# A change to a kernel

A Trainium2 kernel in Tile. Each change is traced through the code before it is run; then its result is given, and at the end why.

## The inputs

From the reference program:

~~~python
kernel_name = 'mk_conv_attn_hybrid_d2_conv_nhwc256_362c03'
~~~

The reference program's inputs, by name, type and shape:

~~~text
x: float32 [1, 64, 64, 256]
L0_conv_W1: float32 [256, 256, 1, 1]
L0_conv_W3: float32 [256, 256, 3, 3]
L0_conv_W5: float32 [256, 256, 5, 5]
L0_conv_Wdw: float32 [768, 1, 3, 3]
L0_conv_Wproj: float32 [256, 256, 1, 1]
L0_conv_temperature: float32 [8, 1, 1]
L1_attn_in_proj_w: float32 [2, 1024, 256]
L1_attn_conv_w: float32 [2, 512, 4]
L1_attn_conv_b: float32 [2, 512]
L1_attn_x_proj_w: float32 [2, 48, 512]
L1_attn_dt_proj_w: float32 [2, 512, 16]
L1_attn_dt_proj_b: float32 [2, 512]
L1_attn_A_log: float32 [2, 512, 16]
L1_attn_Dp: float32 [2, 512]
L1_attn_out_proj_w: float32 [2, 256, 512]
L1_attn_ln_g: float32 [256]
L1_attn_ln_b: float32 [256]
L1_attn_w1: float32 [512, 256]
L1_attn_b1: float32 [512]
L1_attn_w2: float32 [256, 512]
L1_attn_b2: float32 [256]
L1_ffn_Wr: float32 [256, 8]
L1_ffn_br: float32 [8]
L1_ffn_W1: float32 [8, 256, 512]
L1_ffn_b1: float32 [8, 512]
L1_ffn_W2: float32 [8, 512, 256]
L1_ffn_b2: float32 [8, 256]
L1_ffn_gamma: float32 [256]
L1_ffn_beta: float32 [256]
~~~

## The kernel

This version passes the check below. Parts that the changes do not touch are left out, as marked.

~~~python
from contextlib import ExitStack
import concourse.bass as bass
import concourse.tile as tile
from concourse import mybir
from concourse._compat import with_exitstack
from concourse.masks import make_identity
FP = mybir.dt.float32
BF = mybir.dt.bfloat16
I32 = mybir.dt.int32
U32 = mybir.dt.uint32
AF = mybir.ActivationFunctionType
ALU = mybir.AluOpType
# ... lines 13 to 15 left out
P = 128
# ... lines 17 to 19 left out
CT = C // P
N = 512
NCH = NT // N
NB = NT // P
ROWS = N // W
NE = 8
# ... lines 26 to 28 left out
ET = DI // P
DS = 16
# ... lines 31 to 47 left out
    for _ in range(n):
# ... lines 49 to 54 left out
class Ctx:
    def __init__(self, tc, pool, rows, small):
        nc = self.nc = tc.nc
        self.rows = rows
# ... lines 59 to 61 left out
        self.ident = pool.tile([P, P], FP, name="ident")
# ... lines 63 to 74 left out
def layer_norm(cx, pool, new_psum, src, dst, mul=None, rest=0, centred=False, halves=False):
    nc = cx.nc
    xc = src
    def summed(x):
        if halves:
            both = pool.tile([P, N], FP, name="ln_both", tag="ln_rstd", bufs=1)
            nc.vector.tensor_tensor(both, x[:, 0, :], x[:, 1, :], ALU.add)
            yield "PE"
        ps = new_psum()
        if halves:
            nc.tensor.matmul(ps, cx.mean_mat, both, start=True, stop=True)
        else:
            for t in range(CT):
                nc.tensor.matmul(ps, cx.mean_mat, x[:, t, :], start=t == 0, stop=t == CT - 1)
        return ps
    if not centred:
        ps = yield from summed(src)
        yield "DVE"
        xc = pool.tile([P, CT, N], FP, name="ln_xc", tag="ln_xc", bufs=1)
        nc.vector.tensor_tensor(xc, src, ps[:, None, :].to_broadcast([P, CT, N]), ALU.subtract)
    yield "ACT"
    nc.scalar.activation(dst, xc, AF.Square)
    yield "PE"
    ps = yield from summed(dst)
    yield "ACT"
    rstd = pool.tile([P, N], FP, name="ln_rstd", tag="ln_rstd", bufs=1)
    nc.scalar.activation(rstd[0:1, :], ps[0:1, :], AF.Identity, bias=cx.eps[0:1, :])
    row = cx.rows.tile([1, N], FP, name="ln_row", tag="ln_row", bufs=2)
    nc.sync.dma_start(out=row, in_=rstd[0:1, :])
    few = pool.tile([P, N // P], FP, name="ln_few", tag="ln_few", bufs=1)
    nc.sync.dma_start(out=few, in_=row.rearrange("o (p j) -> (o p) j", p=P))
    for at in range(1 + rest):
        yield "POOL" if at == rest else "DMA"
    nc.gpsimd.tensor_tensor(few, few, cx.minus_half, ALU.pow)
    inv = cx.rows.tile([1, N], FP, name="ln_inv", tag="ln_inv", bufs=2)
    nc.sync.dma_start(out=inv.rearrange("o (p j) -> (o p) j", p=P), in_=few)
    nc.sync.dma_start(out=rstd, in_=inv.to_broadcast([P, N]))
    for at in range(1 + rest):
        yield "POOL" if at == rest else "DMA"
    (mul or nc.vector).tensor_tensor(dst, xc, rstd[:, None, :].to_broadcast([P, CT, N]), ALU.mult)
    yield "ACT"
def deviations(cx, few, ps, sq, cols=range(N // P)):
    nc, at = cx.nc, slice(cols[0], cols[-1] + 1)
# ... lines 118 to 124 left out
def spread(cx, ps, diag, few, cols=range(N // P)):
# ... lines 126 to 129 left out
    at = slice(P * cols[0], P * cols[-1] + P)
    cx.nc.tensor.matmul(ps[:, at], cx.mean_mat, diag[:, at], start=True, stop=True)
def conv_phase(cx, xT, w1, w3, w5, temp, qd, kd, vd, uk, uv):
    nc, tc = cx.nc, cx.tc
    HR = 32
    LAG = 24
    TX = W // 4
    with ExitStack() as ctx:
        one = ctx.enter_context(tc.tile_pool(name="a_one", bufs=1))
# ... lines 139 to 143 left out
        pms = ctx.enter_context(tc.tile_pool(name="a_pms", bufs=1, space=PSUM))
# ... lines 145 to 192 left out
            y = tp.tile([P, 4, 32], FP, name="py", tag="t")
            nc.vector.tensor_tensor(y, x, first_of[:, None, :].to_broadcast([P, 4, 32]), ALU.mult)
            ps = pms.tile([P, N], FP, name="ps", tag=f"ps{t}")
# ... lines 196 to 215 left out
        def weights(kind, co, dy, r):
# ... lines 217 to 233 left out
            for i in (3, 5) if kind == "v" else (3,):
                o, store = pair(i)
                w_ = w if i == 3 else w[::-1]
                if kind == "k":
                    madd(x, w_[2], 4.0, w_[0])
                    odd = w_[1]
                else:
# ... lines 241 to 243 left out
                    odd = y
# ... lines 245 to 335 left out
        at = {"load": 0, "job": 0, "used": 0}
# ... lines 337 to 410 left out
        def sides(pad, r0):
            rows = slice(0 if r0 > 1 else r0, r0 + HR)
# ... lines 413 to 472 left out
            ps = pms.tile([P, N], FP, name="ps", tag="ps0")
# ... lines 474 to 478 left out
        def norm_inverse(chunks, ps):
# ... lines 480 to 485 left out
            for j, (_, kind, t, _) in enumerate(chunks):
                back.append(pms.tile([P, N], FP, name="ps", tag=f"ps{j}"))
# ... lines 488 to 519 left out
        with tc.manual_schedule(engines=ORDERED):
# ... lines 521 to 534 left out
            ps = pms.tile([P, N], FP, name="ps", tag="ps0")
# ... lines 536 to 542 left out
            ps = pms.tile([P, N], FP, name="ps", tag="ps1")
# ... lines 544 to 567 left out
            first = inputs("k", 0)
# ... lines 569 to 651 left out
class Early:
    def __init__(self, cx, pool, w_in, w_x, w_dt):
        nc = self.nc = cx.nc
        self.cx, self.pool = cx, pool
# ... lines 656 to 671 left out
    def stage(self, ud, pair):
        nc, cx = self.nc, self.cx
# ... lines 674 to 689 left out
        for h in range(0, ET, 2):
# ... lines 691 to 698 left out
            for v in range(2):
                nc.scalar.activation(
                    xp[:, h + v, 0:N], ps[:, v, :], AF.Identity, bias=cx.col("convb0", h + v)
                )
            yield
def diagonals(cx, tp, d):
    for j in range(ET * 4):
        cx.nc.vector.tensor_scalar(tp[:, j, :], cx.ident, cx.col(f"convw{d}", j), None, ALU.mult)
# ... lines 707 to 710 left out
def attention_phase(cx, early, xT, wproj, qd, kd, vd, x1d, ud):
    nc, tc = cx.nc, cx.tc
    with ExitStack() as ctx:
        one = ctx.enter_context(tc.tile_pool(name="b_one", bufs=1))
        qp = ctx.enter_context(tc.tile_pool(name="b_q", bufs=2))
        ep = ctx.enter_context(tc.tile_pool(name="b_e", bufs=10))
        sp = ctx.enter_context(tc.tile_pool(name="b_s", bufs=4))
        sm = ctx.enter_context(tc.tile_pool(name="b_sm", bufs=1))
        wp = ctx.enter_context(tc.tile_pool(name="b_w", bufs=4))
        op = ctx.enter_context(tc.tile_pool(name="b_o", bufs=2))
        tl = ctx.enter_context(tc.tile_pool(name="b_tl", bufs=1))
# ... lines 722 to 725 left out
        wpj = tl.tile([P, CT, C], FP, name="wpj")
        ones = tl.tile([P, 32], FP, name="ones")
# ... lines 728 to 734 left out
        now, held = [0], [False]
        def bank(nm, odd):
            return pav.tile([P, N], FP, name=nm, tag=f"bank{(now[0] + odd) % 2}")
# ... lines 738 to 745 left out
        def project(c, oT):
            xr = tl.tile([P, CT, N], FP, name="xr", tag="xr")
            nc.sync.dma_start(out=xr, in_=xT[:, N * c : N * c + N].rearrange("(t p) n -> p t n", p=P))
            yield
            x1 = tl.tile([P, CT, N], FP, name="x1", tag="x1")
            for co in range(CT):
# ... lines 752 to 757 left out
                nc.vector.tensor_tensor(x1[:, co, :], xr[:, co, :], ps, ALU.add)
                yield
            nc.sync.dma_start(out=x1d[c], in_=x1)
            if c == NCH - 1:
                return
            u = tl.tile([P, CT, N], FP, name="u", tag="xr")
            yield from layer_norm(cx, tl, aside, x1, u, None, 1, halves=True)
            nc.sync.dma_start(out=ud[c], in_=u)
            yield
        def add(xs, ys, out=None, first=False):
            out = out or [(wp if first else sp).tile([P, 2, N], FP, name="s", tag="s") for _ in xs]
            for x, y, z in zip(xs, ys, out):
                nc.vector.tensor_tensor(z, x, y, ALU.add)
            return out
        def weigh(g, kb, es):
# ... lines 773 to 778 left out
            if kb == NB - 1:
                g.o = sm.tile([P, N], FP, name="o", tag="o")
                nc.scalar.copy(g.o, g.av)
        def gather(g, kb, ss):
            if kb == 7:
                g.sums = [ss]
            elif g.last and kb == NB - 1:
                g.sums.append(ss)
            else:
                for x, y in zip(g.sums[0], ss):
                    nc.gpsimd.dma_start(out=x, in_=y, accum_op=ALU.add)
        def sum_up(g):
            g.den = bank("den", 1)
            for h in range(4):
                for ss in g.sums:
                    nc.tensor.matmul(
                        g.den[32 * h : 32 * h + 32, :], ones, ss[h // 2][:, h % 2, :],
                        start=ss is g.sums[0], stop=ss is g.sums[-1],
# ... lines 797 to 801 left out
            else:
                turning.append(turn(g, rs))
        def turn(g, rs):
            nc.scalar.copy(rs, g.den)
            rows = cx.rows.tile([4, N], FP, name="den_rows", tag="den_rows", bufs=2)
            for h in range(4):
                nc.sync.dma_start(out=rows[h : h + 1, :], in_=rs[32 * h : 32 * h + 1, :])
            yield
            few = sm.tile([P, 4 * N // P], FP, name="den_few", tag="den_few")
            nc.sync.dma_start(out=few, in_=rows.rearrange("h (p j) -> (h p) j", j=4 * N // P))
            yield
            nc.vector.reciprocal(few, few)
            back = cx.rows.tile([4, N], FP, name="den_back", tag="den_back", bufs=2)
            nc.sync.dma_start(out=back.rearrange("h (p j) -> (h p) j", j=4 * N // P), in_=few)
# ... lines 816 to 818 left out
        def divide(g, rs):
            nc.vector.tensor_tensor(g.oT[:, g.t, :], g.o, rs, ALU.mult)
            if g.t == CT - 1 and not g.last:
                queue.append(project(g.c, g.oT))
# ... lines 823 to 828 left out
        for c in range(NCH):
# ... lines 830 to 833 left out
            for t in range(CT):
                g, sums = Group(c, t, oT), None
                for kb in range(NB):
# ... lines 837 to 844 left out
                    for i in range(2):
                        e = ep.tile([P, 2, N], FP, name="e", tag="e")
                        nc.scalar.activation(e, ps[i], AF.Exp)
                        es.append(e)
# ... lines 849 to 856 left out
                    if kb % 8 == 1:
                        sums = add(last[2], es, None, kb == 1)
                    elif kb % 8:
                        add(sums, es, sums)
                    if kb % 8 == 7:
                        gather(g, kb, sums)
# ... lines 863 to 865 left out
                    if turning and kb in (7, 9, 11, 18) and not step(turning[0]):
                        turning.pop(0)
                    if (c, t, kb) == (NCH - 2, 1, 12):
                        queue.append(early.stage(ud, pair))
                    if queue and (held[0] or kb % 2 and 6 < kb < 30):
                        held[0] = False
                        if not step(queue[0]):
                            queue.pop(0)
# ... lines 874 to 877 left out
def general_attention_phase(cx, xT, wproj, over, qs, qd, kd, vd, md, x1d, ud):
    nc, tc = cx.nc, cx.tc
    with tc.tile_pool(name="g_q", bufs=2) as pool:
# ... lines 881 to 885 left out
    with ExitStack() as ctx:
        one = ctx.enter_context(tc.tile_pool(name="g_one", bufs=1))
        kbp = ctx.enter_context(tc.tile_pool(name="g_kb", bufs=1))
        ep = ctx.enter_context(tc.tile_pool(name="g_e", bufs=4))
        sm = ctx.enter_context(tc.tile_pool(name="g_sm", bufs=2))
        tl = ctx.enter_context(tc.tile_pool(name="g_tl", bufs=1))
        psc = ctx.enter_context(tc.tile_pool(name="g_psc", bufs=2, space=PSUM))
        pav = ctx.enter_context(tc.tile_pool(name="g_pav", bufs=2, space=PSUM))
        pmx = ctx.enter_context(tc.tile_pool(name="g_pmx", bufs=1, space=PSUM))
# ... lines 895 to 912 left out
        def rows(p, h):
            r = 64 * (p % 2) + 32 * h
            return slice(r, r + 32)
        def load_pair(p):
            i = p % 2
            for h in range(2):
                nc.sync.dma_start(out=kz[i][64 * h : 64 * h + 32, :], in_=kd[p // 2][rows(p, h), :])
# ... lines 920 to 922 left out
        def maxima(p):
# ... lines 924 to 927 left out
            def load_q(c):
                for h in range(2):
                    nc.gpsimd.dma_start(
                        out=qb[c % 3][64 * h : 64 * h + 32, h, :], in_=qd[p // 2][rows(p, h), N * c : N * c + N]
# ... lines 932 to 949 left out
            nc.tensor.transpose(ps[0:64, 0, 0:P], nmx.rearrange("p h b -> p (h b)"), cx.ident)
# ... lines 951 to 954 left out
        def project(c):
            xr = tl.tile([P, CT, N], FP, name="xr", tag="xr")
# ... lines 957 to 966 left out
            x1 = tl.tile([P, CT, N], FP, name="x1", tag="x1")
            nc.vector.tensor_tensor(x1, xr, ps, ALU.add)
            nc.sync.dma_start(out=x1d[c], in_=x1)
            yield
            u = tl.tile([P, CT, N], FP, name="u", tag="u")
            yield from layer_norm(cx, tl, lambda: pmx.tile([P, 2, N], FP, name="mx", tag="mx")[:, 0, :], x1, u)
            nc.sync.dma_start(out=ud[c], in_=u)
            yield
        def load_qx(p, c):
            q_t = qx[c % 3]
            for h in range(2):
                nc.sync.dma_start(
                    out=q_t[64 * h : 64 * h + 32, h, :], in_=qd[p // 2][rows(p, h), N * c : N * c + N]
# ... lines 980 to 986 left out
        for p in range(4):
# ... lines 988 to 991 left out
            for c in range(NCH):
# ... lines 993 to 1017 left out
                for h in range(2):
                    nc.vector.reciprocal(rs[64 * h : 64 * h + 32, :], av[64 * h + 32 : 64 * h + 64, :])
                    nc.vector.tensor_tensor(
                        oT[rows(p, h), p // 2, N * c : N * c + N],
# ... lines 1022 to 1027 left out
def mamba_phase(cx, early, w_in, w_x, w_out, w1, w2, x1d, ud, bcd, dtd, x2d, u2d, usum):
    nc, tc = cx.nc, cx.tc
    with ExitStack() as ctx:
        one = ctx.enter_context(tc.tile_pool(name="c_one", bufs=1))
        pr = ctx.enter_context(tc.tile_pool(name="c_pr", bufs=2))
        sp = ctx.enter_context(tc.tile_pool(name="c_sp", bufs=1))
        bcp = ctx.enter_context(tc.tile_pool(name="c_bc", bufs=5))
        dtp = ctx.enter_context(tc.tile_pool(name="c_dt", bufs=3))
        up = ctx.enter_context(tc.tile_pool(name="c_u", bufs=3))
        hp = ctx.enter_context(tc.tile_pool(name="c_h", bufs=4))
        ip = ctx.enter_context(tc.tile_pool(name="c_i", bufs=2))
        tl = ctx.enter_context(tc.tile_pool(name="c_tl", bufs=1))
        pda = ctx.enter_context(tc.tile_pool(name="c_pda", bufs=2, space=PSUM))
        py = ctx.enter_context(tc.tile_pool(name="c_py", bufs=1, space=PSUM))
        pmm = ctx.enter_context(tc.tile_pool(name="c_pmm", bufs=2, space=PSUM))
# ... lines 1043 to 1046 left out
        odd = one.tile([P, 2], FP, name="odd")
        nc.vector.tensor_reduce(odd, cx.ident.rearrange("p (a b) -> p b a", b=2), AX.X, ALU.add)
        nc.vector.tensor_scalar(odd[:, 1:2], odd[:, 1:2], 1e33, None, ALU.mult)
        nc.vector.memset(odd[:, 0:1], 0.0)
        for d in range(2):
# ... lines 1052 to 1054 left out
            ):
                if d == 0 and have is not None:
                    lst.append(have)
                    continue
                t_ = one.tile(shape, FP, name=f"{nm}{d}")
                nc.sync.dma_start(out=t_, in_=src[d])
                lst.append(t_)
            aneg.append(one.tile([P, ET * DS], FP, name=f"aneg{d}"))
            halo.append(halos[:, d])
            st = one.tile([P, DI // 32, SQ], FP, name=f"state{d}")
            nc.vector.memset(st, 0.0)
            state.append(st)
            if d == 0:
                taps.append(early.taps)
                continue
            tp = one.tile([P, ET * 4, P], FP, name=f"taps{d}")
            diagonals(cx, tp, d)
            taps.append(tp)
# ... lines 1073 to 1078 left out
        for d in range(2):
            for e in range(ET):
                nc.vector.tensor_scalar(
                    skip[d][:, e, :].rearrange("q (j p) -> q j p", j=4), cx.ident.rearrange("q (p j) -> q j p", j=4),
# ... lines 1083 to 1088 left out
        def mm_psum():
            return pmm.tile([P, N], FP, name="mm", tag="mm")
        def tl_psum():
            return ptl.tile([P, N], FP, name="tl", tag="tl")
        def in_proj(d, u, e):
            ps = mm_psum()
            for t in range(CT):
                nc.tensor.matmul(
                    ps, win[d][:, t, P * e : P * e + P], u[:, t, ::-1] if d else u[:, t, :],
                    start=t == 0, stop=t == CT - 1,
                )
            return ps
        def load_u(i):
            c, d = divmod(i, 2)
            u = early.new_u()
            nc.sync.dma_start(out=u, in_=ud[NCH - 1 - c if d else c])
            gots[i] = {"u": u}
        def in_pair(q, e):
            return [in_proj(q % 2, gots[q]["u"], e), in_proj(q % 2, gots[q]["u"], e + 1)]
        def few():
            return sp.tile([P, N], FP, name="few", tag="few", bufs=3)
        def prepare(q):
            d, got = q % 2, gots[q]
            ps = in_pair(q, 0)
# ... lines 1113 to 1115 left out
            nc.scalar.copy(xp[:, :, 0:3], halo[d])
            for v in range(2):
                nc.scalar.copy(xp[:, v, 3:], ps[v])
            ps = in_pair(q, 2)
            yield
            yield
            for v in range(2):
                nc.scalar.copy(xp[:, 2 + v, 3:], ps[v])
            nc.scalar.copy(halo[d], xp[:, :, N : N + 3])
            for _ in range(4):
                yield
            xc = None
            for e in range(ET + 1):
                if e > 0:
                    xc = got["xc"] = xc or pr.tile([P, ET, N], FP, name="xc", tag="xc")
                    nc.scalar.activation(xc[:, e - 1, :], ps, AF.Identity, bias=cx.col(f"convb{d}", e - 1))
                if e < ET:
                    ps = mm_psum()
                    for k in range(4):
                        nc.tensor.matmul(
                            ps, taps[d][:, 4 * e + k, :], xp[:, e, k : k + N], start=k == 0, stop=k == 3
                        )
                yield
            nc.scalar.activation(xc, xc, AF.Silu)
            exp_and_log()
            yield
            ps = mm_psum()
# ... lines 1143 to 1160 stand in the diff
                    ps = mm_psum()
                    nc.tensor.matmul(ps, wdt[r, P * e : P * e + P], xd[r, :], start=True, stop=True)
                yield
# ... lines 1164 to 1211 stand in the diff
                eng.tensor_tensor(dt[:, e, 0:1], dt[:, e, 0:1], odd[:, 1:2], ALU.add)
                for w, piece in enumerate((dt[:, e, :], x)):
                    nc.sync.dma_start(out=dtd[2 * q + w][e].rearrange("p j n -> (p j) n"), in_=piece)
        def load_first(q, h):
            t_ = got_first[q, h] = ip.tile([P, 4, 2], FP, name="first_r", tag="first_r", bufs=1)
            rows = first_rows.pop((q, h)).rearrange("(c j) e -> c (j e)", j=4)
            nc.sync.dma_start(out=t_.rearrange("p j e -> p (j e)"), in_=rows[:, None].to_broadcast([32, 4, 8]))
        def carry(q, h, part):
            tiles = slice(2 * h, 2 * h + 2)
            if part == 0:
                x = brought[q, h] = ip.tile([P, 2, 2, SQ], FP, name="brought", tag="in")
                first = got_first.pop((q, h)).rearrange("p (a b) e -> p e a b", b=2)[:, :, :, 1]
                a = aneg[q % 2].rearrange("p (e a b k) -> p e a b k", e=ET, a=2, b=2)[:, tiles, :, 1, :]
                nc.gpsimd.tensor_tensor(x, a, first[..., None].to_broadcast([P, 2, 2, SQ]), ALU.mult)
            elif part == 1:
                nc.scalar.activation(brought[q, h], brought[q, h], AF.Exp)
            else:
                old = state[q % 2].rearrange("p (e a b) k -> p e a b k", a=2, b=2)[:, tiles, :, 1, :]
                nc.gpsimd.tensor_tensor(brought[q, h], brought[q, h], old, ALU.mult)
        def load_bc(i, k):
            tiles = []
            for nm, r in (("b", 0), ("c", DS)):
                t_ = bcp.tile([P, N], FP, name=nm, tag=nm)
                rows = bcd[i][r : r + DS, :].rearrange("(s k) n -> k s n", s=4)[k]
                nc.sync.dma_start(out=t_, in_=rows[None].to_broadcast([32, 4, N]))
                tiles.append(t_)
            bcs[i, k] = tiles
        def load_dt(i, e, j):
            tiles = []
            for v, nm in enumerate(("dtr", "dtxr")):
                t_ = dtp.tile([P, 2, N], FP, name=nm, tag=nm)
                rows = dtd[2 * i + v][e, :, j : j + 2, :].rearrange("p j n -> p (j n)")
                nc.sync.dma_start(
                    out=t_.rearrange("p j n -> p (j n)"), in_=rows[:, None].to_broadcast([32, 4, 2 * N])
                )
                tiles.append(t_)
            dts[i, e, j] = tiles
        def output(i):
            c, d = divmod(i, 2)
            g = gots[i]["xc"]
            if d == 0:
                m_of[c] = tl.tile([P, CT, N], FP, name="m", tag="m", bufs=2)
            for co in range(CT):
                ps = mm_psum()
                for f in range(ET):
                    nc.tensor.matmul(
                        ps, wout[d][:, f, P * co : P * co + P], g[:, f, :], start=f == 0, stop=f == ET - 1
                    )
                yield
                if d == 0:
                    nc.scalar.copy(m_of[c][:, co, :], ps)
                else:
                    nc.vector.tensor_tensor(m_of[c][:, co, :], m_of[c][:, co, :], ps, ALU.add)
            yield
# ... lines 1266 to 1281 stand in the diff
            ]
            for f in range(FT):
                ps = tl_psum()
                for t in range(CT):
                    nc.tensor.matmul(ps, w1s[:, t, P * f : P * f + P], hn[:, t, :], start=t == 0, stop=t == CT - 1)
                yield "ACT"
                a = a1[f // 2][:, f % 2, :]
                nc.scalar.activation(a, ps, AF.Identity, scale=0.01, bias=b1c[:, f : f + 1])
                yield "PE"
                nc.vector.scalar_tensor_tensor(a, ps, cx.col("b1", f), a, ALU.add, ALU.max)
            x2 = m
            for co in range(CT):
                ps = tl_psum()
# ... lines 1295 to 1298 left out
                yield "DMA"
                yield "PE"
# ... lines 1301 to 1304 left out
            u2 = tl.tile([P, CT, N], FP, name="u2", tag="hn")
            yield from layer_norm(cx, tl, tl_psum, x2, u2, nc.gpsimd, 2)
            nc.sync.dma_start(out=u2d[c], in_=u2)
            nc.vector.tensor_reduce(usum[:, :, c : c + 1], u2, AX.X, ALU.add)
            yield "DMA"
        def start():
            got, xp = gots[0], early.xp
            x1 = tl.tile([P, CT, N], FP, name="x1", tag="a1b")
            nc.gpsimd.dma_start(out=x1, in_=x1d[NCH - 1])
            un = tl.tile([P, CT, N], FP, name="un", tag="hn")
            norm = layer_norm(cx, tl, tl_psum, x1, un, nc.gpsimd)
            gots[1] = {"u": un}
            nc.scalar.copy(halo[0], xp[:, :, N : N + 3])
            xc = got["xc"] = pr.tile([P, ET, N], FP, name="xc", tag="xc")
# ... lines 1319 to 1324 left out
            pd = mm_psum()
            for e in range(ET):
                nc.tensor.matmul(pd[0:nx, :], wx[0][:, e, :], xc[:, e, :], start=e == 0, stop=e == ET - 1)
            xd = few()[0:nx, :]
            nc.scalar.copy(xd, pd[0:nx, :])
            nc.sync.dma_start(out=bcd[0], in_=xd[DR:nx, :])
            load_bc(0, 0)
            ex = early.wide("ex")[:, :, 0:N]
            dt = got["dt"] = sp.tile([P, ET, N], FP, name="dt", tag="dt")
            def soft(e):
                ps = mm_psum()
                nc.tensor.matmul(ps, wdt[0:DR, P * e : P * e + P], xd[0:DR, :], start=True, stop=True)
                nc.scalar.activation(ex[:, e, :], ps, AF.Abs, bias=cx.col("dtb0", e))
                nc.vector.tensor_scalar(dt[:, e, :], ps, cx.col("dtb0", e), 0.0, ALU.add, ALU.max)
                nc.scalar.activation(ex[:, e, :], ex[:, e, :], AF.Exp, scale=-1.0)
            def rest(e):
                rd = few()
                nc.vector.tensor_scalar(rd, ex[:, e, :], -1.0, -1.0, ALU.mult, ALU.add)
                nc.vector.scalar_tensor_tensor(rd, rd, 1.0, ex[:, e, :], ALU.add, ALU.add)
                nc.vector.tensor_tensor(dt[:, e, :], dt[:, e, :], rd, ALU.add)
            def log(e):
                nc.scalar.activation(ex[:, e, :], ex[:, e, :], AF.Ln, bias=1.0)
# ... lines 1347 to 1349 left out
            for v in range(2):
                dt_piece(0, v, 0, ex, nc.vector)
# ... lines 1352 to 1369 left out
            zs = in_pair(0, ET)
# ... lines 1371 to 1376 left out
            for h in range(2):
                z = sp.tile([P, 2, N], FP, name="z", tag="z", bufs=3)
                got.setdefault("z", []).append(z)
                for f in range(2):
                    nc.scalar.copy(z[:, f, :], zs[f])
                if h == 0:
                    zs = in_pair(0, ET + 2)
                    for v in range(2):
                        dt_piece(0, v, 1, ex)
# ... lines 1386 to 1390 left out
            dt_piece(0, 0, 2, ex)
            yield
            dt_piece(0, 1, 2)
            yield
            for z in got["z"]:
                nc.scalar.activation(z, z, AF.Silu)
            exp_and_log()
            dt_piece(0, 0, 3, ex)
            yield
            dt_piece(0, 1, 3)
            yield
        def ahead():
            wc = win[0][:, 0, :].rearrange("p (f c) -> p f c", f=ET)
            near, far = win[0][:, 1, 0:P], win[0][:, 1, P : 2 * P]
            m, g = m_of[NCH - 1], gots[2 * NCH - 1]["xc"]
            x1 = early.wide("x1")[:, 0:CT, 0:N]
            nc.sync.dma_start(out=x1, in_=x1d[NCH - 1])
            less, b1p = slab(ET), slab(FT)
            for f in range(ET):
                nc.scalar.activation(
                    wc[:, f, :], wout[1][:, f, :], AF.Identity, scale=-1.0 / C, accum_out=less[:, f : f + 1]
                )
                yield
            for f in range(ET):
                nc.scalar.activation(wc[:, f, :], wout[1][:, f, :], AF.Identity, bias=less[:, f : f + 1])
                yield
            nc.scalar.activation(far, cx.mean_mat, AF.Identity, scale=-1.0)
            nc.gpsimd.tensor_tensor(near, cx.ident, far, ALU.add)
            ps = mm_psum()
# ... lines 1420 to 1429 left out
            end.update(wc=wc, x1=x1, b1p=b1p, centred=[mm_psum() for _ in range(CT)])
# ... lines 1431 to 1440 left out
            end["sum"] = [tl_psum(), None]
# ... lines 1442 to 1447 left out
        def plain(co, *parts):
            for v in parts:
                if v == "x":
                    a, b = cx.ident, end["x1"][:, co, :]
                elif v == "m":
                    a, b = cx.ident, m_of[NCH - 1][:, co, :]
                else:
                    a, b = wout[1][:, v, P * co : P * co + P], gots[2 * NCH - 1]["xc"][:, v, :]
                nc.tensor.matmul(end["sum"][co], a, b, start=v == "x", stop=False)
        def ending():
# ... lines 1458 to 1464 left out
            g = gots[2 * NCH - 1]["xc"]
# ... lines 1466 to 1475 left out
            few = tl.tile([P, N // P], FP, name="ln_few", tag="ln_few")
            deviations(cx, few, mm_psum(), sq)
            plain(1, 2, 3)
            plain(0, 3)
            rs = mm_psum()
            spread(cx, rs, bcp.tile([P, N], FP, name="diag", tag="b"), few)
            hn = dtp.tile([P, CT, N], FP, name="hn_end", tag="dtxr")
            for t in range(CT):
                nc.vector.scalar_tensor_tensor(
                    hn[:, t, :], xc[:, t, :], cx.col("lng", t), rs, ALU.mult, ALU.mult
# ... lines 1486 to 1490 left out
            halves = [tl.tile([P, 2, N], FP, name="a1a", tag=tag) for tag in ("ln_xc", "a1b")]
            def up_proj(f):
                pv[f] = mm_psum() if f < 2 else pair[:, f - 2, :]
                for t in range(CT):
                    nc.tensor.matmul(
                        pv[f], w1s[:, t, P * f : P * f + P], hn[:, t, :], start=t == 0, stop=t == CT - 1
                    )
            def leaky(f):
                a = halves[f // 2][:, f % 2, :]
                nc.scalar.activation(a, pv[f], AF.Identity, scale=0.01, bias=b1c[:, f : f + 1])
# ... lines 1501 to 1522 left out
            nc.scalar.activation(m[:, 0, :], end["sum"][0], AF.Identity, bias=cx.col("b2", 0))
            nc.vector.tensor_scalar(m[:, 1, :], end["sum"][1], cx.col("b2", 1), None, ALU.add)
            nc.sync.dma_start(out=x2d[c], in_=m)
            pm = mm_psum()
# ... lines 1527 to 1529 left out
            u2 = tl.tile([P, CT, N], FP, name="u2", tag="hn")
# ... lines 1531 to 1533 left out
            pz, pl = ptl.tile([P, N], FP, name="tl", tag="tl"), mm_psum()[:, 0:NE]
# ... lines 1535 to 1543 left out
            few2 = tl.tile([P, N // P], FP, name="ln_few", tag="ln_few")
            deviations(cx, few2, mm_psum(), u2)
# ... lines 1546 to 1549 left out
            nc.scalar.activation(z.rearrange("p j e -> p (j e)"), pz[:, 0 : NE * N // P], AF.Identity, scale=1.0 / NT)
# ... lines 1551 to 1555 left out
            rs = mm_psum()
            spread(cx, rs, bcp.tile([P, N], FP, name="diag", tag="b"), few2)
            for t in range(CT):
                nc.vector.tensor_tensor(u2[:, t, :], x2c[:, t, :], rs, ALU.mult)
            nc.scalar.dma_start(out=u2d[c], in_=u2)
        end, used, slab_of = {}, [2 * P], [win[0][:, 1, :]]
        def slab(n):
            used[0] += n
            return slab_of[0][:, used[0] - n : used[0]]
        slots = [
# ... lines 1566 to 1572 stand in the diff
                return
            i, e, k, j = slots[n]
            da = das[n] = pda.tile([P, 2, N], FP, name="da", tag="da")
            for v in range(2):
                a = SQ * (4 * e + j + v) + k
                nc.scalar.activation(
                    da[:, v, :], dts[i, e, j][0][:, v, :], AF.Exp, scale=aneg[i % 2][:, a : a + 1]
                )
        def inflow(n):
            if n >= len(slots):
                return
            i, e, k, j = slots[n]
            u = us[n] = up.tile([P, 2, N], FP, name="dbx", tag="dbx")
# ... lines 1586 to 1590 left out
        def recur(n):
            i, e, k, j = slots[n]
            da, u = das[n], us.pop(n)
            h = hs[n] = hp.tile([P, 2, N], FP, name="h", tag="h")
            if n % SPS in POOLED:
# ... lines 1596 to 1600 left out
            if n % SPS not in POOLED:
# ... lines 1602 to 1605 left out
        def bring(n, pool=False):
# ... lines 1607 to 1612 left out
            x, old = us[n][:, 1, 0:1], brought[i, e // 2][:, e % 2, j // 2, k : k + 1]
            if pool:
                nc.gpsimd.tensor_tensor(x, x, old, ALU.add)
            else:
                nc.scalar.activation(x, x, AF.Identity, bias=old)
        def keep(n):
            i, e, k, j = slots[n]
            g = 4 * e + j
            nc.scalar.copy(state[i % 2][:, g : g + 2, k], das.pop(n)[:, :, N - 1])
        def sum_states(n, js=range(4)):
            i, e, k, _ = slots[n]
            if k == 0:
                ys[i, e] = py.tile([P, N], FP, name="y", tag="y")
                nc.tensor.matmul(ys[i, e], skip[i % 2][:, e, :], gots[i]["xc"][:, e, :], start=True, stop=False)
            for j in js:
                nc.tensor.matmul(
                    ys[i, e][32 * j : 32 * j + 32, :], cx.sel, hs[n + j // 2][:, j % 2, :],
                    start=False, stop=k == SQ - 1,
                )
            if 3 in js:
                del hs[n], hs[n + 1]
        def close(i, e):
            g, z = gots[i]["xc"], gots[i]["z"]
# ... lines 1636 to 1649 stand in the diff
        needs = ["PE"]
        with tc.manual_schedule(engines=ORDERED):
            gots[0] = {"u": early.u}
            begin = start()
            step(begin)
            coming = prepare(1)
            tails, prep, out, last = [], None, None, None
            for n, (i, e, k, j) in enumerate(slots):
                at = n % SPS
                if at == 0:
# ... lines 1660 to 1677 left out
                if n > 0 and (n - 1) % SPS in POOLED:
                    pooled(n - 1)
                if j == 2 and n > 2 and (n - 3) % SPS in POOLED:
                    sum_states(n - 3)
                if j == 0 and n > 0:
                    if (n - 2) % SPS not in POOLED:
# ... lines 1684 to 1688 left out
                if 1 <= at <= 3 and out is not None:
                    step(out)
                    if at == 3:
                        out = None
                        if (i - 1) % 2:
                            tails.append(tail((i - 1) // 2))
                if at == 0 and i > 0:
                    for z in gots[i]["z"]:
                        nc.scalar.activation(z, z, AF.Silu)
                    exp_and_log()
                if i == 0:
                    step(begin)
                step(prep, LATE.get(at, 1) if i == 0 else 1)
# ... lines 1702 to 1709 stand in the diff
                    carry(i + (at > 16), at < 16, 1)
# ... lines 1711 to 1717 stand in the diff
                            tails.pop(0)
                            needs[0] = "PE"
            ending()
def router(cx, slab, logits_ps):
    nc = cx.nc
    logits, nmax, ex, tot = slab(NE), slab(1), slab(NE), slab(1)
    nc.vector.tensor_tensor(logits, logits_ps, cx.col("br", 0, NE), ALU.add)
    nc.vector.tensor_reduce(nmax, logits, AX.X, ALU.max, negate=True)
    nc.scalar.activation(ex, logits, AF.Exp, bias=nmax)
    nc.vector.tensor_reduce(tot, ex, AX.X, ALU.add)
    nc.vector.reciprocal(tot, tot)
    rw = slab(NE)
    nc.vector.tensor_scalar(rw, ex, tot, CAPACITY / NT, ALU.mult, ALU.min)
# ... lines 1731 to 1738 left out
    nc.scalar.activation(ex2, top, AF.Exp, bias=nmax2)
# ... lines 1740 to 1743 left out
    nc.scalar.activation(tw[:, 1:2], near, AF.Exp, scale=tot2)
# ... lines 1745 to 1749 left out
def expert_phase(cx, experts, x2d, u2d, outT):
    nc, tc = cx.nc, cx.tc
    with ExitStack() as ctx:
        one = ctx.enter_context(tc.tile_pool(name="d_one", bufs=1))
        io = ctx.enter_context(tc.tile_pool(name="d_io", bufs=3))
        hp = ctx.enter_context(tc.tile_pool(name="d_h", bufs=2))
        tl = ctx.enter_context(tc.tile_pool(name="d_tl", bufs=2))
        pmm = ctx.enter_context(tc.tile_pool(name="d_pmm", bufs=4, space=PSUM))
        po = ctx.enter_context(tc.tile_pool(name="d_po", bufs=2, space=PSUM))
        pln = ctx.enter_context(tc.tile_pool(name="d_pln", bufs=2, space=PSUM))
# ... lines 1760 to 1775 left out
        for k in range(2):
# ... lines 1777 to 1789 left out
            w2s.append(w2k)
        ps = pln.tile([P, N], FP, name="ln", tag="ln")
# ... lines 1792 to 1794 left out
        def finish(c, r, x):
            o = io.tile([P, CT, N], FP, name="o", tag="o")
            yield from layer_norm(
                cx, tl, lambda: pln.tile([P, N], FP, name="ln", tag="ln"), r, o, centred=True, halves=True
# ... lines 1799 to 1813 left out
        def last_chunk(u, x, h):
            c, both = NCH - 1, (range(0, N // P // 2), range(N // P // 2, N // P))
            r = tl.tile([P, CT, N], FP, name="r", tag="r")
            sq = io.tile([P, CT, N], FP, name="sq", tag="u")
            o = io.tile([P, CT, N], FP, name="o", tag="o")
            few = tl.tile([P, N // P], FP, name="ln_few", tag="ln_few", bufs=1)
            diag = tl.tile([P, N], FP, name="diag", tag="ln_rstd", bufs=1)
            stat = [pln.tile([P, N], FP, name="ln", tag="ln") for _ in range(2)]
            for t in range(CT):
                nc.scalar.activation(x[:, t, :], x[:, t, :], AF.Identity, bias=cx.col("beta", t))
# ... lines 1824 to 1845 left out
            deviations(cx, few, stat[0], sq, both[0])
            part(both[1], 1)
            spread(cx, stat[1], diag, few, both[0])
            deviations(cx, few, stat[0], sq, both[1])
            write(both[0])
            spread(cx, stat[1], diag, few, both[1])
            write(both[1])
        behind = None
        with tc.manual_schedule(engines=ORDERED):
            for c in range(NCH):
                u, h = u_next, hp.tile([P, 2, FT, N], FP, name="h", tag="h")
                for k in range(2):
                    for f in range(FT):
                        ps = pmm.tile([P, N], FP, name="mm", tag="mm")
# ... lines 1860 to 1863 left out
                        nc.scalar.activation(h[:, k, f, :], ps, AF.Gelu, bias=b1s[k][:, f : f + 1])
# ... lines 1865 to 1874 left out
                r = tl.tile([P, CT, N], FP, name="r", tag="r")
# ... lines 1876 to 1886 left out
):
# ... lines 1888 to 1890 left out
    cx = Ctx(tc, const, dram, small)
    cx.gmat_in = gmat
    usum = const.tile([P, CT, NCH - 1], FP, name="usum")
    cx.tw = const.tile([P, 2], FP, name="tw")
    cx.which = const.tile([P, NE], U32, name="which")
    cx.rows_of = const.tile([P, 2, 2], U32, name="rows_of")
    lane = const.tile([P, 2], I32, name="lane")
    nc.gpsimd.iota(lane, [[1, 2]], base=0, channel_multiplier=2)
    cx.lanes = const.tile([P, 2], FP, name="lanes")
# ... lines 1900 to 1933 left out
    with tc.tile_pool(name="early", bufs=1) as pool:
# ... lines 1935 to 1938 left out
    with tc.If(nc.values_load(beyond[0:1, 0:1]) > 0):
        general_attention_phase(cx, xT, wproj, over, qd, qg, kd, vd, md, x1g, ug)
        with tc.tile_pool(name="early", bufs=1) as pool:
            early = Early(cx, pool, w_in, w_x, w_dt)
            early.load()
            with tc.tile_pool(name="g_psx", bufs=2, space=PSUM) as psx:
# ... lines 1945 to 1947 left out
def _layout(i):
# ... lines 1949 to 1980 left out
    small = np.concatenate([fields[n] for n, _ in _FIELDS], axis=1)
# ... lines 1982 to 2004 left out
def kernel(**inputs):
    import numpy as np
    import concourse.bacc as bacc
    from concourse.bass_utils import run_bass_kernel_spmd
# ... lines 2009 to 2019 left out
~~~

## The check

Each version is built for the chip and then run in the instruction-level simulator with its race detector on. The run must end, and the outputs must be finite and agree with the reference within bounds. A version can fail by a data race, a semaphore race, a deadlock, NaN or inf, wrong values, a read of memory that it has not written, or a refusal by the build. The simulator fills memory that was never written with NaN and refuses most reads of bytes that still belong to an earlier tile. Tile gives a tile its slot at its first write; tiles of one tag take their slots in the order in which the code first writes them, while other ready work may be reordered; a deadlock over slots is found when the kernel is built.

## Change 1, to the kernel above

~~~diff
--- before.py
+++ after.py
@@ -1143,18 +1143,23 @@
             nx = DR + 2 * DS
             for e in range(ET):
                 nc.tensor.matmul(ps[0:nx, :], wx[d][:, e, :], xc[:, e, :], start=e == 0, stop=e == ET - 1)
+            z_of(q, 0)
             yield
             xd = few()[0:nx, :]
             nc.scalar.copy(xd, ps[0:nx, :])
+            keep_z(q, 0)
+            z_of(q, 1)
             at = 0 if d else DR
             nc.sync.dma_start(out=bcd[q], in_=xd[at : at + 2 * DS, :])
             yield
             r = slice(32 * d, 32 * d + DR)
             ex = dt = None
             for e in range(ET + 1):
+                if e == 0:
+                    keep_z(q, 1)
                 if e > 0:
                     ex = early.wide("ex")[:, :, 0:N] if e == 1 else ex
-                    dt = dt or sp.tile([P, ET, N], FP, name="dt", tag="dt")
+                    dt = got["dt"] = dt or sp.tile([P, ET, N], FP, name="dt", tag="dt")
                     nc.scalar.activation(ex[:, e - 1, :], ps, AF.Abs, bias=cx.col(f"dtb{d}", e - 1))
                     nc.scalar.activation(dt[:, e - 1, :], ps, AF.Relu, bias=cx.col(f"dtb{d}", e - 1))
                 if e < ET:
@@ -1164,48 +1169,61 @@
             nc.scalar.activation(ex, ex, AF.Exp, scale=-1.0)
             yield
             rds, sums = {}, {}
-            for e in range(ET + 2):
+            def rounding(e):
+                rds[e] = few()
+                nc.scalar.activation(rds[e], ex[:, e, :], AF.Identity, scale=-1.0, bias=-1.0)
+                nc.scalar.add(rds[e], rds[e], 1.0)
+            def total(e):
+                sums[e] = mm_psum()
+                for v, x in enumerate((rds.pop(e), ex[:, e, :], dt[:, e, :])):
+                    nc.tensor.matmul(sums[e], cx.ident, x, start=v == 0, stop=False)
+            def logs(e):
+                nc.scalar.activation(ex[:, e, :], ex[:, e, :], AF.Ln, bias=1.0)
+            def keep_dt(e):
+                nc.scalar.copy(dt[:, e, :], sums[e])
+                if q < 2:
+                    return
+                h = e // 2
+                if e % 2 == 0:
+                    firsts[q, h] = ip.tile([P, 2], FP, name="first", tag="first")
+                nc.scalar.copy(firsts[q, h][:, e % 2 : e % 2 + 1], sums[e][:, 0:1])
+                if e % 2:
+                    first_rows[q, h] = cx.rows.tile([P, 2], FP, name="first_row", tag="first_row", bufs=2)
+                    nc.sync.dma_start(out=first_rows[q, h], in_=firsts[q, h])
+            rounding(0)
+            yield
+            for e in range(ET + 1):
+                if e > 0:
+                    keep_dt(e - 1)
                 if e < ET:
-                    rd = rds[e] = few()
-                    nc.scalar.activation(rd, ex[:, e, :], AF.Identity, scale=-1.0, bias=-1.0)
-                    nc.scalar.add(rd, rd, 1.0)
-                if e > 1:
-                    nc.scalar.copy(dt[:, e - 2, :], sums.pop(e - 2))
-                if 0 < e <= ET:
-                    ps = sums[e - 1] = mm_psum()
-                    for v, x in enumerate((rds.pop(e - 1), ex[:, e - 1, :], dt[:, e - 1, :])):
-                        nc.tensor.matmul(ps, cx.ident, x, start=v == 0, stop=v == 2)
+                    total(e)
+                if e < ET - 1:
+                    rounding(e + 1)
+                if 0 < e < 3:
+                    keep_z(q, e + 1)
                 yield
-            nc.scalar.activation(ex, ex, AF.Ln, bias=1.0)
-            zs = in_pair(q, ET)
-            yield
-            got["dt"] = dt
-            for at, (v, e) in enumerate(((0, 0), (1, 0), (0, 1), (0, 2), (0, 3), (1, 1))):
-                if at == 3 and q > 1:
+                if e < ET:
+                    logs(e)
+                    if e < 2:
+                        z_of(q, e + 2)
+                    nc.tensor.matmul(sums[e], cx.ident, ex[:, e, :], start=False, stop=True)
+                if e > 0:
+                    dt_piece(q, 1, e - 1)
+                if e == 1 and q + 1 < 2 * NCH:
+                    load_u(q + 1)
+                if e == ET and q > 1:
                     load_first(q, 0)
-                dt_piece(q, v, e, ex)
-                if at in (0, 2):
-                    z = sp.tile([P, 2, N], FP, name="z", tag="z", bufs=3)
-                    got.setdefault("z", []).append(z)
-                if at < 4:
-                    nc.scalar.copy(z[:, at % 2, :], zs[at % 2])
-                if at == 1:
-                    zs = in_pair(q, ET + 2)
-                    if q + 1 < 2 * NCH:
-                        load_u(q + 1)
                 yield
+        def z_of(q, e):
+            zs[e] = in_proj(q % 2, gots[q]["u"], ET + e)
+        def keep_z(q, e):
+            if e % 2 == 0:
+                gots[q].setdefault("z", []).append(sp.tile([P, 2, N], FP, name="z", tag="z", bufs=3))
+            nc.scalar.copy(gots[q]["z"][e // 2][:, e % 2, :], zs.pop(e))
         def dt_piece(q, v, e, ex=None, eng=nc.gpsimd):
             dt, xc = gots[q]["dt"], gots[q]["xc"]
             if v == 0:
                 eng.tensor_tensor(dt[:, e, :], dt[:, e, :], ex[:, e, :], ALU.add)
-                if q < 2:
-                    return
-                if e == 0:
-                    firsts[q] = ip.tile([P, ET], FP, name="first", tag="first", bufs=1)
-                nc.gpsimd.tensor_tensor(firsts[q][:, e : e + 1], dt[:, e, 0:1], odd[:, 0:1], ALU.add)
-                if e % 2:
-                    first_rows[q, e // 2] = cx.rows.tile([P, 2], FP, name="first_row", tag="first_row", bufs=2)
-                    nc.sync.dma_start(out=first_rows[q, e // 2], in_=firsts[q][:, e - 1 : e + 1])
             else:
                 x = few()
                 eng.tensor_tensor(x, dt[:, e, :], xc[:, e, :], ALU.mult)
@@ -1266,16 +1284,25 @@
         def tail(c):
             m = m_of[c]
             hn = tl.tile([P, CT, N], FP, name="hn", tag="hn")
-            yield from layer_norm(cx, tl, tl_psum, m, hn, nc.gpsimd, 2)
-            x1 = tl.tile([P, CT, N], FP, name="x1", tag="ln_xc")
+            x1 = tl.tile([P, CT, N], FP, name="x1", tag="a1b")
             nc.sync.dma_start(out=x1, in_=x1d[c])
+            waits = 0
+            for need in layer_norm(cx, tl, tl_psum, m, hn, nc.gpsimd, 2):
+                waits += need == "DMA"
+                if need != "DMA" or waits > 3:
+                    yield need
+                    continue
+                yield "PE" if waits < 3 else "ACT"
+                if waits > 1:
+                    nc.scalar.copy(m[:, waits - 2, :], ps)
+                if waits < 3:
+                    ps = tl_psum()
+                    nc.tensor.matmul(ps, cx.ident, m[:, waits - 1, :], start=True, stop=False)
+                    nc.tensor.matmul(ps, cx.ident, x1[:, waits - 1, :], start=False, stop=True)
             for t in range(CT):
                 nc.scalar.activation(
                     hn[:, t, :], hn[:, t, :], AF.Identity, scale=cx.col("lng", t), bias=cx.col("lnb", t)
                 )
-            yield "DMA"
-            yield "POOL"
-            nc.gpsimd.tensor_tensor(m, x1, m, ALU.add)
             yield "PE"
             a1 = [
                 tl.tile([P, 2, N], FP, name="a1a", tag="ln_xc"), tl.tile([P, 2, N], FP, name="a1b", tag="a1b"),
@@ -1566,7 +1593,7 @@
             (i, e, k, j) for i in range(2 * NCH) for e in range(ET) for k in range(SQ) for j in (0, 2)
         ]
         SPS = ET * SQ * 2
-        firsts, first_rows, got_first, brought = {}, {}, {}, {}
+        zs, firsts, first_rows, got_first, brought = {}, {}, {}, {}, {}
         gots, bcs, dts, m_of, das, us, ys, hs = {}, {}, {}, {}, {}, {}, {}, {}
         def decay(n):
             if n >= len(slots):
@@ -1636,14 +1663,14 @@
             nc.vector.tensor_tensor(g[:, e, :], ys.pop((i, e)), z[e // 2][:, e % 2, :], ALU.mult)
         there = set()
         CARRY = {30: (0, 0), 31: (0, 2), 9: (1, 0), 11: (1, 2)}
-        POOLED = {4, 10, 12, 18, 28}
+        POOLED = {0, 4, 8, 12, 16, 20, 28}
         AHEAD = 5
         LATE = {0: 0, 1: 0, 2: 0, 3: 0, 5: 2, 6: 2, 7: 5, 15: 2, 16: 2, 17: 2}
         LONG = {1, 9, 17, 24}
         FULL = {
-            "PE": {0, 1, 2, 3, 4, 5, 6, 7, 9, 18, 19, 20, 21, 23, 24, 25, 27, 29},
-            "ACT": {0, 6, 7, 8, 9, 16, 17, 18, 19, 20, 21, 22, 23, 30, 31},
-            "POOL": {0, 1, 2, 4, 24, 25, 26, 27, 28, 29, 30, 31},
+            "PE": {1, 2, 3, 4, 5, 6, 7, 9, 18, 20, 21, 22, 24, 27, 29},
+            "ACT": {0, 6, 7, 8, 9, 14, 15, 16, 20, 22, 30, 31},
+            "POOL": {1, 5, 9, 13, 17, 21, 23, 25, 27, 29, 30, 31},
             "DVE": {8, 11, 16, 24},
             "DMA": {},
         }
@@ -1702,8 +1729,6 @@
                 if at >= SPS - AHEAD and i + 2 < 2 * NCH:
                     coming = coming or prepare(i + 2)
                     step(coming)
-                if i > 0 and at in (2, 4):
-                    dt_piece(i, 1, 2 if at == 2 else 3)
                 if at == 1 and i > 1:
                     load_first(i, 1)
                 elif at in (10, 30) and 1 < i + (at > 16) < 2 * NCH:
@@ -1711,7 +1736,7 @@
                 if i == 2 * NCH - 1 and at in (4, 5, 6, 7, 10, 11, 12, 13, 15, 17, 19, 21, 23, 25, 27, 28, 29, 30):
                     last = last or ahead()
                     step(last)
-                for _ in range(1 + (i == 2 * NCH - 1 and at in (4, 6, 7))):
+                for _ in range(1 + 0):
                     if tails and (i == 2 * NCH - 1 or at not in FULL[needs[0]]):
                         needs[0] = next(tails[0], None)
                         if needs[0] is None:
~~~

### Trace

1. Hunks in order.
 - `prepare`, first part: z projections move forward through `z_of`/`keep_z`. This touches PSUM tag "mm" (2 slots), SBUF "z" (3 slots) and `got["dt"]`.
 - `prepare`, second part: softplus becomes a four-matmul sum `sums[e]` in "mm", copied to `dt` by `keep_dt`. This touches "few" (3), `ex`, "first" (now [P,2], 2 slots) and `first_row` (2).
 - `dt_piece`: the `firsts` block goes away.
 - `tail`: x1 moves to tag "a1b", and x1+m is formed by identity matmuls in the "tl" bank.
 - Tables: `zs` is a new dict; POOLED and FULL change.
 - Main loop: the late `dt_piece(i, 1, 2/3)` goes, and the extra tail steps of the last interval go.

2. Names first. `z_of` and `keep_z` are defined beside `prepare`, and `zs` is created before any step runs. `zs` is keyed by e alone; the order is z_of 0, keep 0, z_of 1, keep 1, z_of 2, keep 2, z_of 3, keep 3. Only one `prepare` is in that stretch at a time, so `zs.pop(e)` finds the right entry.

3. Softplus arithmetic. `rounding(e)` gives -(1+ex)+1, `total(e)` adds that, ex and relu with `start=v == 0, stop=False`, then `logs(e)` turns ex into ln(1+ex), and the last matmul adds it with `start=False, stop=True`. Is old ex overwritten before it is summed? `total(e)` is written before the yield and `logs(e)` after it, on the same tile, so Tile sees the write after read. The value equals the old relu + residual + log. `keep_dt(e)` comes one trip later, after the stop matmul. Could the interleaved `z_of` clear accumulate bits? The Trainium skill's PSUM page says a first matmul clears bits over its own 2 KiB bank; [P,512] fp32 fills a bank, so two "mm" tiles never share one.

4. "mm" slots, two of them.
 - wx step: ps takes A, z_of(0) takes B.
 - Next step: the xd copy frees A, keep_z(0) frees B, z_of(1) takes one.
 - e=0 of the dt loop: keep_z(1) comes first, then ps.
 - Sum loop e=0: total(0) takes A; after the yield z_of(2) takes B.
 - e=1: keep_dt(0) frees A, total(1) takes it, keep_z(2) frees B; z_of(3) takes B.
 - e=2: keep_dt(1), total(2), keep_z(3). e=3: only one live.
 The live maximum is two, and each release is written ahead of the next claim.

5. Does another user hold "mm" meanwhile? SPS = 4·4·2 = 32. Lines 1113-1115 are left out; with two yields there, five AHEAD steps end inside the four idle yields, which then cover at 0, 1, 2, just where `output` holds a bank. On that count the conv loop runs at 3..7, wx at 9, dt at 11..15, Exp at 16, rounding(0) at 17, and the sum loop, two yields a trip, at 18..27. keep_dt(3) falls at 26. The next `prepare` claims both banks at 27, after `step(prep...)`. No overlap. `ex` is last read at 25, before the next wide tile at 29.

6. "z" slots. Interval i holds two; z[q][0] is written at 10 and takes the slot that close(i-1,3) freed near 0. z[q][1] is written at 20 and needs close(i,1). Slot 14 is e=1, k=3 and not in POOLED, so sum_states(14) is at 16 and the close belongs there. ACT waits on DVE work written earlier, so no cycle. For i=0, LATE gives 10 steps by at 7, 17 by 14, 23 by 17, so step 26 again lands at 20, behind close(0,1).

7. "few": rounding(e+1) follows total(e), and each `x` of `dt_piece` leaves by DMA. In the sum loop live tiles are at most one rd awaiting its total, one fresh rd and an x; every release depends on earlier-written work. Fine.

8. First columns. `load_first(q, 0)` needs `first_rows[q, 0]`. keep_dt(1) at e=1's column runs in trip e=2 and writes it; load_first is in trip 4, at 27, ahead of CARRY's part 0 at 30. `first_rows[q, 1]` is written in trip 4 at 26; load_first(i,1) is at 1 of the next interval. Is the value taken before `odd[:, 1:2]` adds 1e33? `firsts` reads PSUM `sums[e]`, which never gets that addition. ScalarE reading PSUM is legal, and GpSimd only touches dt in SBUF.

9. Removed `dt_piece(i, 1, 2)` and 3: the loop now issues `dt_piece(q, 1, e - 1)` for e=1..4, all four; q=0 gets 2 and 3 in `start`. Every `dtd` row still has a writer before its `load_dt`. `load_u(q + 1)` stands after z_of(3), the last use of u.

10. `tail`. layer_norm with rest=2 yields DVE, ACT, PE, ACT, DMA, DMA, POOL, DMA, DMA, POOL, ACT. waits=1: yield PE, then ps = m[:,0]+x1[:,0]. waits=2: copy to m[:,0], then ps for half 1. waits=3: yield ACT, copy m[:,1]. waits=4: plain yield. Is m overwritten while the norm still needs it? `xc` = ln_xc was made at the DVE step, and the last multiply reads xc. So m ends as m+x1, as before.

11. The "tl" bank. Left-out lines hide its bufs; with pda at four banks, py one, pmm two, one remains. The variance ps is read into rstd before the first DMA yield, each copy precedes the next tl_psum, and half 1 is copied before the FT loop. It works with one bank. x1 on "a1b" has its last read at half 1, before a1's "a1b" is written; the previous user was the earlier tail's a1.

12. Pacing. For tail(c) in its even interval, PE is first free at 8; stepping by FULL reaches f=3's matmul at 30. In the last interval each at gives one step: f3 finishes at 1, co at 1..4, and the norm's last tl read is near 9, plus any hidden yields in 1295-1298. `ahead` claims tl only after 4+4 yields, so from at 15 on. The lost extra steps do not make them collide. In ordinary odd intervals the tail ends near 30, and its m slot is not wanted until interval 2c+5.

13. POOLED. All entries stay even, at least 4 apart, where the passing set had 10 and 12. Pooled 0: sum_states(0) at 3, sum_states(2) at 4, so k=0's start matmul still comes first; k=3 slots 6, 14, 22, 30 are not pooled. h needs n..n+3, four slots, as exist. The lines that call `bring` for a pooled slot at an interval's start are left out; nothing printed contradicts it, but the new entry 0 does pass there.

14. Space: "first" goes from one [P,4] to two [P,2], practically nothing.

15. Weighing: no printed line yields a fault. The riskiest accesses are the two open "mm" banks across yields, closed by `keep_dt(e - 1)` standing before `total(e)`, and m rewritten inside its own norm, closed by `xc` being a separate tile. Hidden yields and the unseen `bring` call leave some doubt. The forecast is a pass.

Verdict before the run: it passes the check (chance of passing: 75 in 100).

### Result

The version passed the check.

## Why change 1 passed

A near version deadlocked:

~~~text
DeadlockException: Deadlock detected!
Tile dtr_16403 (needed by I-16404, InstDMACopy from kernel.py::1262) is waiting for a slot of tag 'dtr' (without tag= or offset=, a tile's tag is its name) of pool 'c_dt' (bufs=3); all of that tag's slots are held by dtr_16189, dtr_16239, dtr_16357.
Tile m_16323 (needed by I-16341, InstTensorCopy from kernel.py::1280) is waiting for a slot of tag 'm' (without tag= or offset=, a tile's tag is its name) of pool 'c_tl' (bufs=2); all of that tag's slots are held by m_13658, m_14985.
[cut]
~~~

From that version to this one:

~~~diff
--- before.py
+++ after.py
@@ -1669,7 +1669,7 @@
         LONG = {1, 9, 17, 24}
         FULL = {
-            "PE": {0, 1, 2, 3, 4, 5, 6, 7, 9, 10, 18, 19, 20, 21, 22, 24, 27, 29},
-            "ACT": {0, 6, 7, 8, 9, 12, 13, 14, 15, 16, 18, 20, 22, 23, 29, 30, 31},
-            "POOL": {0, 1, 2, 4, 5, 8, 9, 12, 13, 16, 17, 20, 21, 22, 23, 25, 27, 28, 29, 30, 31},
+            "PE": {1, 2, 3, 4, 5, 6, 7, 9, 18, 20, 21, 22, 24, 27, 29},
+            "ACT": {0, 6, 7, 8, 9, 14, 15, 16, 20, 22, 30, 31},
+            "POOL": {1, 5, 9, 13, 17, 21, 23, 25, 27, 29, 30, 31},
             "DVE": {8, 11, 16, 24},
             "DMA": {},
~~~

The tightest place is the pacing of `tail(c)`. Tag "m" has two slots, and `m_of[c + 2]` is first written by `nc.scalar.copy(m_of[c][:, co, :], ps)` in interval 2c+5, at 2. The reads of m by `tail(c)` must be written before that.

With the new FULL, on the printed yields, a tail starts at 8 of interval 2c+2, issues its f=3 matmul at 30, and ends at 30 of interval 2c+3. The next one starts on time, so no backlog forms.

With the near version's fuller sets the same count gives f=0 at 8 of 2c+3, the mean of the second norm at 8 of 2c+4, and the end at 5 of 2c+5. Only `tails[0]` is stepped, so the following tail begins at 8 of 2c+5 instead of 2c+4. For it, the subtraction that last reads m comes at 9 of 2c+7, while the copy into a new m is at 2 of 2c+7. The ordered copy then waits on reads written behind it.

The message shows this: `m_16323`, needed by an InstTensorCopy, waits for a slot while two m tiles hold both slots. The `dtr` wait is likely a consequence. The rule is the code's slot count plus the message. Left-out lines in the co loop could move the counts.

On a chip. No chip run of this version is shown, and a pass in the simulator leaves that open.

The trace in hindsight. Step 12 decided it: "the tail ends near 30, and its m slot is not wanted until interval 2c+5" recounts correctly, and an end in the odd interval leaves no backlog for the next tail. It did not spell out that backlog, and step 15 ranked other accesses as riskiest. Step 11 is false in "the previous user was the earlier tail's a1": for `tail(0)` it is `x1` in `start`, also on tag "a1b"; the conclusion stands. Steps 5 and 6 rest on an assumed two yields in left-out lines, step 12 on no extra yields in the co loop, step 13 on the unseen `bring` call. The pass shows that none of these points made a fault in the check; it does not confirm the counts themselves.

To carry over. When a table that paces a generator changes, count one whole pass against both the interval in which its tile's slot is next claimed and the start of the next generator in the queue, since a small overrun delays every later one.
